# A change to a kernel

A Trainium2 kernel in raw Bass. Each change is traced through the code before it is run; then its result is given, and at the end why.

## The inputs

From the reference program:

~~~python
kernel_name = 'mk_flamingo_gated_d4_seqx_r8_97fbf6'
~~~

The reference program's inputs, by name, type and shape:

~~~text
x: float32 [2, 512, 128]
ctx_1024: float32 [2, 77, 128]
mask_1x1xSxS2_bk1: bool [1, 1, 512, 77]
mask_BxSx1_ik1: int32 [2, 512, 1]
g_xattn: float32 [4]
g_ffn: float32 [4]
L0_xattn_Wq: float32 [128, 128]
L0_xattn_Wk: float32 [128, 128]
L0_xattn_Wv: float32 [128, 128]
L0_xattn_Wp: float32 [128, 128]
L0_xattn_bp: float32 [128]
L0_xattn_lq1: float32 [4]
L0_xattn_lk1: float32 [4]
L0_xattn_lq2: float32 [4]
L0_xattn_lk2: float32 [4]
L0_xattn_subln_w: float32 [8]
L0_ffn_router_w: float32 [128, 8]
L0_ffn_w1: float32 [8, 128, 512]
L0_ffn_w2: float32 [8, 512, 128]
L1_xattn_Wq: float32 [128, 128]
L1_xattn_bq: float32 [128]
L1_xattn_Wk: float32 [128, 128]
L1_xattn_bk: float32 [128]
L1_xattn_Wv: float32 [128, 128]
L1_xattn_bv: float32 [128]
L1_xattn_Wo: float32 [128, 128]
L1_xattn_bo: float32 [128]
L1_ffn_W_r: float32 [128, 128]
L1_ffn_W_k: float32 [128, 128]
L1_ffn_W_v: float32 [128, 128]
L1_ffn_mu_r: float32 [128]
L1_ffn_mu_k: float32 [128]
L2_xattn_Wq: float32 [128, 128]
L2_xattn_bq: float32 [128]
L2_xattn_Wk: float32 [128, 128]
L2_xattn_bk: float32 [128]
L2_xattn_Wv: float32 [128, 128]
L2_xattn_bv: float32 [128]
L2_xattn_Wo: float32 [128, 128]
L2_xattn_bo: float32 [128]
L2_ffn_router_w: float32 [8, 128]
L2_ffn_router_bias: float32 [8]
L2_ffn_sw1: float32 [128, 256]
L2_ffn_sw3: float32 [128, 256]
L2_ffn_sw2: float32 [256, 128]
L2_ffn_ew1: float32 [8, 128, 128]
L2_ffn_ew2: float32 [8, 128, 128]
L3_xattn_Wq: float32 [128, 128]
L3_xattn_bq: float32 [128]
L3_xattn_Wk: float32 [128, 128]
L3_xattn_bk: float32 [128]
L3_xattn_Wv: float32 [128, 128]
L3_xattn_bv: float32 [128]
L3_xattn_Wo: float32 [128, 128]
L3_xattn_bo: float32 [128]
L3_ffn_mosa_router_w: float32 [128, 8]
L3_ffn_mosa_wqkv: float32 [128, 8, 192]
L3_ffn_mosa_wo: float32 [512, 128]
L3_ffn_dense_wqkv: float32 [128, 8, 192]
L3_ffn_dense_wo: float32 [512, 128]
~~~

## The kernel

This version passes the check below. Parts that the changes do not touch are left out, as marked.

~~~python
from contextlib import ExitStack
import numpy as np
import concourse.bass as bass
from concourse import mybir
F32 = mybir.dt.float32
I32 = mybir.dt.int32
U8 = mybir.dt.uint8
ALU = mybir.AluOpType
ACT = mybir.ActivationFunctionType
AX = mybir.AxisListType
D = 128
B = 2
T = 512
N = B * T
NT = N // 128
TB = T // 128
SK = 77
E = 8
CAP = N // E
F = 512
EPS = 1e-5
BIG = 3.0e38
NEG = -1.0e30
LAMBDA_INIT = 0.8 - 0.6 * float(np.exp(-0.3 * 4))
ATTN = [dict(layer=0, nsub=4, nh=8, scale=0.5),
        dict(layer=2, nsub=2, nh=8, scale=8 ** -0.5),
        dict(layer=3, nsub=2, nh=4, scale=128 ** -0.5)]
for _c in ATTN:
    _c["rows"] = _c["nh"] * SK
    _c["chunks"] = [(c, min(128, _c["rows"] - c)) for c in range(0, _c["rows"], 128)]
KBANK = [4, 7, 6]
VBANK = [(6, 6), (2, 4), (2, 3)]
NG = 3
GK = 3 * SK
CUT = 116
HEAD0 = ((0, 3), (3, 3), (6, 2))
WIDE0 = 32 * NG
def chunk0(g, c):
    return (c * CUT, min(CUT, GK - c * CUT))
PREFETCHED = (1, 5, 7)
def spread_bank(i, b):
    return {(7, 1): 4, (3, 1): 7, (4, 1): 7}.get((i, b), 2 * b + 1)
def centre_bank(i, b):
    if b and i in PREFETCHED:
        return 5
    return 6 if (i, b) in ((3, 1), (4, 1)) else 2 * b
NHD = 8
HP = 64
ROT = 32
SEL = T // 8
# ... lines 51 to 58 stand in the diff
NS = len(TURNS) * PAIRS
def tiles_done(n):
    r, i = divmod(n, len(TURNS))
    return TB * r + (1, 2, 4)[i]
RING = [("pair", 0), ("turn", 0), ("pair", 1)]
for _n in range(1, NS):
    RING.append(("turn", _n))
    if _n % 3 == 2 and _n // 3 + 2 < PAIRS:
        RING.append(("pair", _n // 3 + 2))
def ring_banks(kind, n):
    at = 2 * (RING.index((kind, n)) % 2)
    return slice(at, at + 2)
FILL = {1: (("values", 4), None, None),
        2: (("values", 5), None, None),
        3: (("values", 6), None, None),
        4: (("values", 7), None, ("spread", 0)),
        5: ((0, "columns"), None, None),
        6: ((0, "ranks"), None, None),
        7: (None, None, ("spread", 1)),
        8: ((0, "gather"), (0, "angles"), None),
        9: ((0, "slots"), (0, "swapped"), None),
        10: ((0, "qk"), (0, "v"), ("spread", 2)),
        11: ((0, "scores"), None, None),
        12: ((0, "weights"), (1, "gather"), None),
        13: ((0, "sums"), (1, "angles"), ("spread", 3)),
        14: ((0, "out0"), (0, "out1"), None),
        15: ((0, "y"), None, None),
        16: ((1, "slots"), (1, "swapped"), ("spread", 4)),
        17: ((1, "qk"), (1, "v"), None),
        18: ((1, "scores"), None, None),
        19: ((1, "weights"), None, ("spread", 5)),
        20: ((1, "sums"), None, None),
        21: ((1, "out0"), (1, "out1"), None),
        22: (None, None, ("spread", 6))}
SPARSE = [f for n in sorted(FILL) for f in FILL[n] if f and f[0] in range(B) and f[1] != "y"]
BANK7 = [("tokens", 1)] + [f for n in sorted(FILL) for f in FILL[n] if f] + [("spread", 7), (1, "y")]
def fill(n, k):
    return FILL.get(n, (None, None, None))[k]
TURNED_BANK = [None, (4, 5, 7, 5, 7)]
DVE_CHUNKS = [None, (0,)]
ROW_BANKS, MAX_BANK, SUM_BANK, KEY_BANKS = (0, 1), 2, 3, (4, 5, 6, 7)
NU3 = 4
FIRST = dict(query=8, q_placed=8, scores=16, max=16, max_turned=8, added=8, turned_scores=48, exps=48, weighed=8,
             o_placed=8, turned_sums=8, taken=8, turned=2, att_done=2, projected=2, y_placed=2)
def signals(c):
    return dict(wide=1, keys=1, k_placed=1, values=B, v_placed=B)
def copied(a, u, j):
    own, all_ = DVE_CHUNKS[a], range(len(ATTN[a]["chunks"]))
    mine = [k for k in all_ if (k in own) == (j in own)]
    name = "by_dve" if j in own else "by_act"
# ... lines 109 to 182 left out
def build(nc, A, out):
    with ExitStack() as ctx:
        sems = {}
        def S(name):
            if name not in sems:
                sems[name] = ctx.enter_context(nc.semaphore(name))
            return sems[name]
# ... lines 190 to 265 left out
        den = sb("den", [128, 4, T])
        den4 = den[0:32]
        oT = den[0:WIDE0, 0]
# ... lines 269 to 299 left out
        SW = [den[:, 2 * r:2 * r + 2] for r in range(2)]
# ... lines 301 to 334 left out
        def _(sp):
            for n, group in enumerate(loads):
                if n == lot["wm"]:
                    sp.wait_ge(S("x_ready_0"), 6)
                    sp.wait_ge(S("x_ready_1"), 6)
                if n == lot["ew1"]:
# ... lines 341 to 344 left out
                    sp.wait_ge(S("x_ready_0"), 1)
                    sp.wait_ge(S("x_ready_1"), 1)
# ... lines 347 to 378 left out
        def _(pe):
            def mm(o, l, r, start=True, stop=True):
                return nc.tensor.matmul(o, l, r, start=start, stop=stop, skip_group_check=True)
            def keep_clock(bank, *widths):
                for w in widths:
                    mm(PS[:, bank, 0:w], ident, cst[:, 0:w])
            def ln_centre(i, b):
                if i > 0:
                    pe.wait_ge(S(f"x_ready_{b}"), i)
                elif b == 0:
                    arrived(pe, "xT", "const")
                mm(PS[:, centre_bank(i, b), :], C("center"), xb[b]).then_inc(S(f"ln_centered_{b}"), 1)
            def ln_variance(i, b):
                pe.wait_ge(S(f"ln_sq_{b}"), i + 1)
                mm(PS[:, spread_bank(i, b), :], C("mean"), sq[:, b, :]).then_inc(S(f"ln_var_{b}"), 1)
            def layernorm(i):
                for part in (ln_centre, ln_variance):
# ... lines 396 to 417 left out
            def attention0():
                def query(u, bank):
# ... lines 420 to 464 left out
                def project(b):
                    pe.wait_ge(S("st_att_done"), b + 1)
                    mm(PS[:, 7, :], wa0[:, 3, :], att[:, b, :]).then_inc(S("st_projected"), 1)
                for b in range(B):
                    ln_centre(0, b)
                for b in range(B):
                    ln_variance(0, b)
# ... lines 472 to 483 left out
                query(0, 7)
# ... lines 485 to 489 left out
                query(1, 4)
                query(2, 5)
                pe.wait_ge(S("l0_v_placed"), 1)
                query(3, 6)
                query(4, 7)
                query(5, 3)
                scores(0, 1)
                pe.wait_ge(S("st_q_placed"), 2)
                query(6, 4)
                pe.wait_ge(S("st_q_placed"), 3)
                query(7, 5)
# ... lines 501 to 503 left out
                for u in range(NU):
# ... lines 505 to 516 left out
                    if u == 7:
                        project(0)
# ... lines 519 to 532 left out
                keep_clock(2, 512)
                pe.wait_ge(S("st_taken"), NU - 1)
                turn_sums(NU - 1)
                ln_centre(1, 0)
                keep_clock(2, 512)
                ln_variance(1, 0)
                keep_clock(2, 512, 512)
                turn(1)
                keep_clock(2, 512)
                project(1)
                keep_clock(2, 512, 512)
# ... lines 544 to 547 left out
            def scores2(u, tiles):
                c = ATTN[1]
                b, n = divmod(u, 2)
                if n == 0 and tiles[0] == 0:
                    pe.wait_ge(S("at_k_built"), 2 * (b + 1))
                    pe.wait_ge(S("at_q_placed"), 2 * (b + 1))
                if u + tiles[0] > 0:
                    pe.wait_ge(S("at_left"), TB * u + tiles[0])
                width = c["rows"] // 4
                for t in tiles:
                    for g in range(4):
                        strip = slice(32 * g, 32 * g + 32)
                        last = mm(PS[:, g, (t - tiles[0]) * width:(t - tiles[0]) * width + width],
                                  QA[strip, u, t * 128:(t + 1) * 128], KA[1][strip, b, n, :])
                last.then_inc(S("at_scores"), 1)
            def attention(a, i, w):
# ... lines 564 to 609 left out
                def project(b):
                    pe.wait_ge(s_("att_done"), b + 1)
                    mm(PS[:, 7, :], w[:, 3, :], att[:, b, :]).then_inc(s_("projected"), 1)
                def ending(b):
                    yield lambda: turn(b)
                    yield lambda: project(b)
# ... lines 616 to 619 left out
                for u in range(len(units)):
                    more = u + 1 < len(units)
                    if more:
                        scores2(u + 1, (0, 1))
# ... lines 624 to 628 left out
                    if more:
                        scores2(u + 1, (2, 3))
# ... lines 631 to 637 left out
                ln_centre(i + 1, 0)
                step()
                ln_variance(i + 1, 0)
# ... lines 641 to 643 left out
            def attention3():
                def query(u, bank):
# ... lines 646 to 699 left out
                def project(b):
# ... lines 701 to 704 left out
                query(0, 4)
                query(1, 5)
# ... lines 707 to 710 left out
                query(2, 6)
                scores(0, 1)
                query(3, SUM_BANK)
                turn_max(0)
                scores(1, 0)
                for u in range(NU3):
# ... lines 717 to 725 left out
                    if u == 3:
                        turn(0)
                        keep_clock(ROW_BANKS[0], 512)
                        project(0)
                    weigh(u)
                ln_centre(7, 0)
                turn_sums(NU3 - 1)
                ln_variance(7, 0)
                turn(1)
                keep_clock(KEY_BANKS[0], 512)
                project(1)
                pe.wait_ge(S("st_y_placed"), FIRST["y_placed"] + B)
            def moe():
                arrived(pe, "rw0")
                for b in range(B):
                    if b == 0:
                        ln_centre(1, 1)
                    else:
                        ln_variance(1, 1)
                        keep_clock(2, 512, 512)
# ... lines 746 to 754 left out
                keep_clock(0, 512)
# ... lines 756 to 804 left out
                        last = mm(PS[:, 6 + e % 2, 0:128], hid[:, e % 2, f * 128:(f + 1) * 128], w2[:, e, f, :],
                                  start=(f == 0), stop=(f == 3))
                    last.then_inc(S("moe_down"), 1)
                up(0)
                for e in range(E):
                    if e + 1 < E:
                        up(e + 1)
                    if e >= 1:
                        combine(e - 1, 0)
                    down(e)
                combine(E - 1, 0)
            def combine(e, b):
                pe.wait_ge(S("moe_eo"), e + 1)
                pe.wait_ge(S("moe_GT"), E * b + e + 1)
                mm(PS[:, 2 + b, :], eo[:, e, :], GC[b][e % 2], start=(e == 0), stop=(e == E - 1)).then_inc(S("moe_combined"), 1)
            def between():
                def lin_query(b):
                    pe.wait_ge(S(f"ln_h_{b}"), 3)
                    mm(PS[:, 4 + 2 * b, :], wa1[:, 0, :], h[b]).then_inc(S("between"), 1)
                def lin_sums(b):
                    pe.wait_ge(S("lin_kvs"), 2)
                    pe.wait_ge(S("lin_qf"), b + 1)
                    mm(PS[:, 2 * b + 1, :], kvs[:, 2 + b, :], qf[:, b, :]).then_inc(S("between"), 1)
                    mm(PS[:, 2 * b, :], kvs[:, b, :], qf[:, b, :]).then_inc(S("between"), 1)
                def lin_project(b):
                    pe.wait_ge(S("lin_att"), b + 1)
                    mm(PS[:, 4 + 2 * b, :], wa1[:, 3, :], att[:, b, :]).then_inc(S("between"), 1)
                def mixed(b, n, bank):
                    pe.wait_ge(S("wmix"), 4)
                    pe.wait_ge(S(f"ln_h_{b}"), 4)
                    mm(PS[:, bank, :], wmix[:, 2 * n, :], h[b], stop=False)
                    mm(PS[:, bank, :], wmix[:, 2 * n + 1, :], hp[:, b, 0:T], start=False).then_inc(S("between"), 1)
                def mix_values(b, bank):
                    pe.wait_ge(S("mix_k2"), b + 1)
                    mm(PS[:, bank, :], wf1[:, 2, :], att[:, b, :]).then_inc(S("between"), 1)
                combine(0, 1)
                combine(1, 1)
                ln_centre(2, 0)
                combine(2, 1)
                ln_variance(2, 0)
                combine(3, 1)
                combine(4, 1)
                lin_query(0)
                combine(5, 1)
                lin_sums(0)
                combine(6, 1)
                combine(7, 1)
                lin_project(0)
                ln_centre(2, 1)
# ... lines 854 to 879 stand in the diff
                query2(1, 1, 5)
            def experts():
                arrived(pe, "sw13", "sw2", "ew1", "ew2")
                def ups(n):
                    j, b = divmod(n, 2)
                    if n >= 2:
                        pe.wait_ge(S("ex_act"), n - 1)
                    if j < 2:
                        if n >= 2:
                            pe.wait_ge(S("ex_prod"), n - 1)
                        mm(PS[:, 2 + n % 2, :], sw13[:, 0, j * 128:(j + 1) * 128], h[b]).then_inc(S("ex_up"), 1)
                        mm(PS[:, 4 + n % 2, :], sw13[:, 1, j * 128:(j + 1) * 128], h[b]).then_inc(S("ex_gate"), 1)
                    else:
                        mm(PS[:, 2 + n % 2, :], ew1[:, j - 2, :], h[b]).then_inc(S("ex_up"), 1)
                def downs(n):
                    j, b = divmod(n, 2)
                    if j < 2:
                        pe.wait_ge(S("ex_prod"), n + 1)
                        mm(PS[:, b, :], sw2[:, j, :], PTB[:, n, :], start=(j == 0), stop=False).then_inc(S("ex_down"), 1)
                        return
                    pe.wait_ge(S("ex_act"), n + 1)
                    if n == 4:
                        pe.wait_ge(S("ex_prod"), 4)
                    if n == 6:
                        pe.wait_ge(S("ex_sig"), 1)
                    if n >= 8:
                        pe.wait_ge(S("ex_summed"), n - 7)
                    for t in range(TB):
                        last = mm(PS[:, 4 + n % 4, t * 128:(t + 1) * 128], PTB[:, 4 + n % 4, t * 128:(t + 1) * 128],
                                  ew2[:, j - 2, :])
                    last.then_inc(S("ex_routed"), 1)
                def logits(b):
                    for t in range(TB):
                        n = b * TB + t
                        last = mm(PS[:, 6, n * 8:n * 8 + 8], h[b][:, t * 128:(t + 1) * 128], rw0[:, 8:16])
                    return last
                pe.wait_ge(S("ln_h_0"), 6)
                ln_centre(5, 1)
                logits(0)
                ln_variance(5, 1)
                ups(0)
                pe.wait_ge(S("ln_h_1"), 6)
                logits(1).then_inc(S("ex_logits"), 1)
                for n in range(1, 21):
                    if n < 20:
                        ups(n)
                    downs(n - 1)
                for b in range(B):
                    pe.wait_ge(S("ex_summed"), 15 + b)
# ... lines 929 to 931 left out
            def final_layer():
# ... lines 933 to 1064 left out
                def bank7_free(f):
# ... lines 1066 to 1072 left out
                    elif before7[1] == "y":
                        pe.wait_ge(S("x_ready_0"), 8)
# ... lines 1075 to 1091 left out
                keep_clock(3, 512, 512)
# ... lines 1093 to 1095 left out
                ln_centre(7, 1)
                router(0)
                ln_variance(7, 1)
# ... lines 1099 to 1102 left out
                keep_clock(3, 512, 512)
# ... lines 1104 to 1136 left out
        def _(act):
            A_ = nc.scalar.activation
            link = Chain(act, "act_own")
            def ln_squares(i, b):
                act.wait_ge(S(f"ln_centered_{b}"), i + 1)
                A_(sq[:, b, :], PS[:, centre_bank(i, b), :], ACT.Square).then_inc(S(f"ln_sq_{b}"), 1)
            def ln_root(i, b):
                act.wait_ge(S(f"ln_var_{b}"), i + 1)
                link(A_(xc[:, b, :], PS[:, spread_bank(i, b), :], ACT.Ln, bias=C("eps")))
                A_(xc[:, b, :], xc[:, b, :], ACT.Exp, scale=-0.5).then_inc(S(f"ln_rstd_{b}"), 1)
            def norm(i, b):
                ln_squares(i, b)
                ln_root(i, b)
            def layernorm(i):
                for b in range(B):
                    ln_squares(i, b)
                for b in range(B):
                    ln_root(i, b)
# ... lines 1155 to 1171 left out
            def weights2(u, t):
                act.wait_ge(S("at_pool_diffs"), TB * u + t + 1)
                tile = WQS[u % 2][:, t, :]
                A_(tile, tile, ACT.Exp, scale=ATTN[1]["scale"]).then_inc(S("at_exps"), 1)
            def attention(a, i):
# ... lines 1177 to 1181 left out
                def project(b):
# ... lines 1183 to 1193 left out
                for u, (b, s) in enumerate(units):
# ... lines 1195 to 1197 left out
                    if more:
                        weights2(u + 1, 0)
                    copy(u, 3)
                    copy(u, 4)
                    if more:
                        for t in range(1, TB):
                            weights2(u + 1, t)
                    step()
                    if s == nsub - 1:
                        todo += [nothing]
                        todo += [lambda b=b: project(b)]
# ... lines 1209 to 1213 left out
            def attention3():
                def place(u, bank):
                    act.wait_ge(S("st_query"), FIRST["query"] + u + 1)
# ... lines 1217 to 1225 left out
                def project(b):
# ... lines 1227 to 1231 left out
                for u in range(NU3):
                    weights(u)
                    if u == 3:
                        project(0)
                    sums(u)
                norm(7, 0)
                project(1)
            def attention0():
# ... lines 1240 to 1252 left out
                def project(b):
                    act.wait_ge(S("st_projected"), b + 1)
                    A_(yb[:, b, :], PS[:, 7, :], ACT.Identity, bias=V("bp")).then_inc(S("st_y_placed"), 1)
                for b in range(B):
                    ln_squares(0, b)
# ... lines 1258 to 1260 left out
                for b in range(B):
                    ln_root(0, b)
# ... lines 1263 to 1269 left out
                for u in range(4 * B):
# ... lines 1271 to 1273 left out
                    if u > 0:
                        sums(u - 1)
                    weights(u, 1)
                    if u == 7:
                        project(0)
                sums(4 * B - 1)
                norm(1, 0)
                root(1)
                project(1)
            def moe():
                norm(1, 1)
                for b in range(B):
                    act.wait_ge(S("moe_logits"), b + 1)
                    nc.scalar.copy(htok[:, b * TB:(b + 1) * TB, :],
                                   PS[:, 4 + b, :].rearrange("p (t f) -> p t f", t=TB)).then_inc(S("moe_htok"), 1)
                act.wait_ge(S("moe_diff"), 1)
                A_(rt[:, 2, :], rt[:, 1, :], ACT.Exp).then_inc(S("moe_exp"), 1)
                context(1, "bk2", ACT.Identity, "bo2")
                act.wait_ge(S("lin_kv"), 1)
                nc.scalar.copy(vs[:], PS[0:SK, 6, 256:512].rearrange("p (b f) -> p b f", b=B))
                A_(kf[:], PS[0:SK, 6, 0:256].rearrange("p (b f) -> p b f", b=B), ACT.Relu, scale=8 ** -0.5).then_inc(S("lin_kf"), 1)
                act.preload_act_table_set(GELUS)
                act.wait_ge(S("lin_sum"), 1)
                nc.scalar.copy(kvs, PS[:, 6, :].rearrange("p (n f) -> p n f", n=2 * B)).then_inc(S("lin_kvs"), 1)
                context(2, "bk3", ACT.Tanh, "bo3")
                act.wait_ge(S("moe_slots"), 1)
                for k in range(2):
                    nc.scalar.copy(destb[:, k * 512:(k + 1) * 512], PS[:, 4 + k, :]).then_inc(S("moe_bcopied"), 1)
                act.wait_ge(S("moe_slots"), 2)
                for k in range(2):
                    nc.scalar.copy(gateb[:, k * 512:(k + 1) * 512], PS[:, 6 + k, :]).then_inc(S("moe_bcopied"), 1)
                for e in range(E):
                    act.wait_ge(S("moe_up"), e + 1)
                    if e >= 2:
                        act.wait_ge(S("moe_down"), e - 1)
                    A_(hid[:, e % 2, :], PS[:, 4 + e % 2, :], ACT.Gelu_apprx_tanh).then_inc(S("moe_gelu"), 1)
                act.preload_act_table_set(ROOTS)
            def between():
                def lin_shares(b):
                    act.wait_ge(S("between"), product("den", b))
                    link(A_(xc[:, b, :], PS[:, 2 * b + 1, :], ACT.Ln, bias=C("tiny")))
                    A_(xc[:, b, :], xc[:, b, :], ACT.Exp, scale=-1.0).then_inc(S("lin_rec"), 1)
                def lin_project(b):
                    act.wait_ge(S("between"), product("project", b))
                    A_(yb[:, b, :], PS[:, 4 + 2 * b, :], ACT.Identity, bias=V("bo1")).then_inc(S("lin_y"), 1)
                def mix_gate(b, bank):
                    act.wait_ge(S("between"), product("r", b))
                    A_(PTB[:, 4 + b, :], PS[:, bank, :], ACT.Tanh, scale=0.5).then_inc(S("mix_gate"), 1)
                norm(2, 0)
                lin_shares(0)
# ... lines 1324 to 1351 stand in the diff
                norm(5, 1)
                act.wait_ge(S("ex_logits"), 1)
                A_(rt[:, 0, :], PS[:, 6, 0:64], ACT.Sigmoid).then_inc(S("ex_sig"), 1)
                for n in range(20):
                    act.wait_ge(S("ex_up"), n + 1)
                    if 4 <= n < 8:
                        act.wait_ge(S("ex_prod"), n - 3)
                    elif n >= 8:
                        act.wait_ge(S("ex_routed"), n - 7)
                    A_(PTB[:, 4 + n % 4, :], PS[:, 2 + n % 2, :],
                       ACT.Silu if n < 4 else ACT.Gelu).then_inc(S("ex_act"), 1)
                act.preload_act_table_set(ROOTS)
            def final_layer():
                def pair(r):
                    if r >= 2:
                        act.wait_ge(S("d_scores"), 2 * TB * (r - 1))
                    at = ring_banks("pair", r).start
                    for j in range(2):
                        act.wait_ge(S("d_pair"), 2 * r + j + 1)
                        A_(QK[r % 2][:, j, :], PS[:, at + j, :], ACT.Copy,
                           scale=(HP ** -0.5, 1.0)[j]).then_inc(S("d_raw"), 1)
                def router(b):
                    act.wait_ge(S("sp_router"), b + 1)
                    nc.scalar.copy(wk[32 * b:32 * b + 8, :], PS[0:8, (7, 5)[b], :]).then_inc(S("sp_work"), 1)
                    act.wait_ge(S("sp_tokens"), b + 1)
                    nc.scalar.copy(htok[:, b * TB:(b + 1) * TB, :],
                                   PS[:, 6 + b, :].rearrange("p (t f) -> p t f", t=TB)).then_inc(S("sp_htok"), 1)
                def values(n, k, bank):
                    act.wait_ge(S("d_values"), k + 1)
                    nc.scalar.copy(VD[n], PS[:, bank, :]).then_inc(S("d_v_placed"), 1)
                def exps(n):
                    r, i = divmod(n, 3)
                    to = 0
                    if n >= 2:
                        act.wait_ge(S("d_groups"), n - 1)
                    if r >= 2 and i == 0:
                        act.wait_ge(S("d_wide"), r - 1)
                    act.wait_ge(S("d_max"), tiles_done(n))
                    for k, t in enumerate(TURNS[i]):
                        for z in range(2):
                            A_(PR[n % 2][:, z, to:to + (t + 1) * 128],
                               PS[:, ring_banks("turn", n).start + z, to:to + (t + 1) * 128], ACT.Exp,
                               bias=mxd[:, n % 2, k, z:z + 1],
                               accum_out=dend[:, r % 2, t, z:z + 1]).then_inc(S("d_exps"), 1)
                        to += (t + 1) * 128
                def turned(n):
                    act.wait_ge(S("d_groups"), n + 1)
                    if n >= 2:
                        act.wait_ge(S("d_weighed"), 2 * (n - 1))
                    width = 128 * sum(t + 1 for t in TURNS[n % 3])
# ... lines 1402 to 1463 left out
        def _(dve):
            link = Chain(dve, "dve_own")
            v = nc.vector
            def ln_scale(i, b):
                dve.wait_ge(S(f"ln_rstd_{b}"), i + 1)
                v.tensor_tensor(h[b], PS[:, centre_bank(i, b), :], xc[:, b, :], ALU.mult).then_inc(S(f"ln_h_{b}"), 1)
            def layernorm(i):
                for b in range(B):
                    ln_scale(i, b)
# ... lines 1473 to 1504 left out
            def masked2(u, t):
                n = TB * u + t
                tile = WQS[u % 2][:, t, :]
                m = mx[:, n % 2, :]
                dve.wait_ge(S("at_scores"), 2 * u + t // 2 + 1)
                v.tensor_tensor(tile.rearrange("p (g i k) -> p g i k", g=4, k=SK),
                                PS[:, 0:4, t % 2 * 154:t % 2 * 154 + 154].rearrange("p g (i k) -> p g i k", k=SK),
                                mbias[:, t, :].unsqueeze(1).unsqueeze(1).to_broadcast([128, 4, 2, SK]),
                                ALU.add).then_inc(S("at_left"), 1)
                dve.wait_ge(S("at_left"), n + 1)
                if n >= 2:
                    dve.wait_ge(S("at_pool_diffs"), n - 1)
                link(v.tensor_reduce(m, tile.rearrange("p (h k) -> p h k", k=SK), AX.X, ALU.max))
                v.tensor_scalar(m, m, 0.5 * NEG, None, ALU.max).then_inc(S("at_max_taken"), 1)
            def attention(a, i, layer):
# ... lines 1520 to 1548 left out
                for u, (b, s) in enumerate(units):
                    more = u + 1 < len(units)
                    if more:
                        masked2(u + 1, 0)
                    copy(u, 0)
                    if more:
                        for t in range(1, TB):
                            masked2(u + 1, t)
# ... lines 1557 to 1564 left out
                ln_scale(i + 1, 0)
                while todo:
                    step()
            def attention3():
# ... lines 1569 to 1612 left out
                ln_scale(7, 0)
                add(1)
            def attention0():
# ... lines 1616 to 1683 left out
                for b in range(B):
                    ln_scale(0, b)
# ... lines 1686 to 1724 left out
                ln_scale(1, 0)
# ... lines 1726 to 1735 left out
            def moe():
                ln_scale(1, 1)
# ... lines 1738 to 1768 left out
                                    ALU.is_equal).then_inc(S("moe_G"), 1)
                dve.wait_ge(S("moe_gathered"), NT)
                for k in range(2):
                    v.tensor_copy(ein[:, k * 512:(k + 1) * 512], PS[:, k, :]).then_inc(S("moe_ein"), 1)
                context(2)
                dve.wait_ge(S("moe_bcopied"), 4)
                for e in range(E):
                    place_tokens(e, 0)
                    dve.wait_ge(S("moe_down"), e + 1)
                    v.tensor_copy(eo[:, e, :], PS[:, 6 + e % 2, 0:128]).then_inc(S("moe_eo"), 1)
            def place_tokens(e, b):
                if e >= 2:
                    dve.wait_ge(S("moe_combined"), E * b + e - 1)
                v.tensor_scalar(GC[b][e % 2], destb[:, b * T:(b + 1) * T], C("slotid")[:, e:e + 1], None,
                                ALU.is_equal).then_inc(S("moe_GT"), 1)
            def between():
                def moe_add(b):
                    dve.wait_ge(S("moe_combined"), E * (b + 1))
                    link(v.tensor_tensor(yb[:, b, :], gateb[:, b * T:(b + 1) * T], PS[:, 2 + b, :], ALU.mult))
                    residual(b, 4)
                def lin_features(b):
                    dve.wait_ge(S("between"), product("query", b))
                    link(v.tensor_scalar(qf[:, b, :], PS[:, 4 + 2 * b, :], V("bq1"), 8 ** -0.5, ALU.add, ALU.mult))
                    v.tensor_scalar(qf[:, b, :], qf[:, b, :], 0.0, 1e-6, ALU.max, ALU.add).then_inc(S("lin_qf"), 1)
                def lin_divide(b):
                    dve.wait_ge(S("lin_rec"), b + 1)
                    dve.wait_ge(S("between"), product("num", b))
                    v.tensor_tensor(att[:, b, :], PS[:, 2 * b, :], xc[:, b, :], ALU.mult).then_inc(S("lin_att"), 1)
                def lin_add(b):
                    dve.wait_ge(S("lin_y"), b + 1)
                    residual(b, 1)
                def mix_square(b, bank):
                    dve.wait_ge(S("between"), product("k", b))
                    link(v.tensor_scalar(att[:, b, :], PS[:, bank, :], 0.0, None, ALU.max))
                    v.tensor_tensor(att[:, b, :], att[:, b, :], att[:, b, :], ALU.mult).then_inc(S("mix_k2"), 1)
                def mix_add(b, bank):
                    dve.wait_ge(S("between"), product("v", b))
                    dve.wait_ge(S("mix_gate"), b + 1)
                    link(v.scalar_tensor_tensor(yb[:, b, :], PTB[:, 4 + b, :], 1.0, PS[:, bank, :], ALU.add, ALU.mult))
                    v.scalar_tensor_tensor(xb[b], yb[:, b, :], small[:, 14:15], xb[b], ALU.mult,
                                           ALU.add).then_inc(S(f"x_ready_{b}"), 1)
                place_tokens(0, 1)
                place_tokens(1, 1)
                moe_add(0)
                for e in range(2, 6):
                    place_tokens(e, 1)
                ln_scale(2, 0)
                place_tokens(6, 1)
                lin_features(0)
                place_tokens(7, 1)
# ... lines 1819 to 1840 stand in the diff
                    dve.wait_ge(S("ex_sig"), 1)
                    link(v.tensor_tensor(rt[:, 1, :], rt[:, 0, :], V("rbias"), ALU.add))
                    first_max(rt[:, 1, :], rt[:, 2, :], rt[:, 5, :], r8t[:, 0, :])
                    link(v.scalar_tensor_tensor(rt[:, 1, :], rt[:, 2, :], NEG, rt[:, 1, :], ALU.mult, ALU.add))
                    first_max(rt[:, 1, :], rt[:, 3, :], rt[:, 5, :], r8t[:, 0, :])
                    link(v.tensor_tensor(rt[:, 2, :], rt[:, 2, :], rt[:, 3, :], ALU.add))
                    link(v.tensor_tensor(rt[:, 4, :], rt[:, 2, :], rt[:, 0, :], ALU.mult))
                    link(v.tensor_reduce(r8t[:, 1, :], v3(rt[:, 4, :]), AX.X, ALU.add))
                    link(v.tensor_scalar(r8t[:, 2, :], r8t[:, 1, :], 1e-9, None, ALU.add))
                    link(v.reciprocal(r8t[:, 3, :], r8t[:, 2, :]))
                    link(v.tensor_scalar(r8t[:, 4, :], r8t[:, 1, :], 1e-9, None, ALU.is_gt))
                    link(v.tensor_tensor(r8t[:, 3, :], r8t[:, 3, :], r8t[:, 4, :], ALU.mult))
                    link(v.tensor_scalar(r8t[:, 4, :], r8t[:, 4, :], -0.5, 0.5, ALU.mult, ALU.add))
                    link(v.tensor_tensor(v3(rt[:, 4, :]), v3(rt[:, 4, :]),
                                         r8t[:, 3, :].unsqueeze(2).to_broadcast([128, 8, 8]), ALU.mult))
                    link(v.tensor_tensor(v3(rt[:, 2, :]), v3(rt[:, 2, :]),
                                         r8t[:, 4, :].unsqueeze(2).to_broadcast([128, 8, 8]), ALU.mult))
                    v.tensor_tensor(rt[:, 9, :], rt[:, 4, :], rt[:, 2, :], ALU.add).then_inc(S("ex_comb"), 1)
                for n in range(4):
                    if n == 2:
                        routing()
                    dve.wait_ge(S("ex_act"), n + 1)
                    dve.wait_ge(S("ex_gate"), n + 1)
                    v.tensor_tensor(PTB[:, n, :], PTB[:, 4 + n, :], PS[:, 4 + n % 2, :],
                                    ALU.mult).then_inc(S("ex_prod"), 1)
                dve.wait_ge(S("ex_comb"), 1)
                for n in range(4, 20):
                    e, b = n // 2 - 2, n % 2
                    dve.wait_ge(S("ex_routed"), n - 3)
                    if e > 0:
                        dve.wait_ge(S("ex_summed"), n - 5)
                    for t in range(TB):
                        at = (b * TB + t) * 8 + e
                        part, total = PS[:, 4 + n % 4, t * 128:(t + 1) * 128], htok[:, b * TB + t, :]
                        if e == 0:
                            last = v.tensor_scalar(total, part, rt[:, 9, at:at + 1], None, ALU.mult)
                        else:
                            last = v.scalar_tensor_tensor(total, part, rt[:, 9, at:at + 1], total, ALU.mult, ALU.add)
                    last.then_inc(S("ex_summed"), 1)
                for b in range(B):
                    dve.wait_ge(S("ex_whole"), b + 1)
                    v.scalar_tensor_tensor(xb[b], PS[:, b, :], tg[:, 6:7], xb[b], ALU.mult,
                                           ALU.add).then_inc(S(f"x_ready_{b}"), 1)
            def final_layer():
                v.memset(wk, 0.0).then_inc(S("sp_cleared"), 1)
                def maxima(n):
                    r, i = divmod(n, 3)
                    dve.wait_ge(S("d_scores"), 2 * tiles_done(n))
                    both = PS[:, ring_banks("turn", n), :]
# ... lines 1890 to 2017 left out
                ln_scale(7, 1)
# ... lines 2019 to 2063 left out
        def _(pool):
# ... lines 2065 to 2105 left out
                    table = lambda name: C3(name).unsqueeze(1).to_broadcast([128, 2, T])
                    pool.wait_ge(S(f"d_moved_{r % 2}"), 64 * ((r + r % 2) // 2))
                    g.tensor_tensor(turned, turned, table("ropes"), ALU.mult).then_inc(S("d_roped"), 1)
                    g.tensor_tensor(qk, qk, table("ropec"), ALU.mult).then_inc(S("d_roped"), 1)
                    pool.wait_ge(S("d_roped"), 3 * r + 1)
                    g.tensor_tensor(qk, qk, turned, ALU.add).then_inc(S("d_roped"), 1)
                pool.wait_ge(S("pool_set"), POOL_SET["last"])
                first_keys()
                for r in range(1, PAIRS):
                    rope(r)
            g.memset(padded[:], 0.0).then_inc(S("bias_cleared"), 1)
            g.memset(hp[:, :, 0:1], 0.0).then_inc(S("pool_set"), 1)
            g.memset(VA0, 0.0).then_inc(S("pool_set"), 1)
            g.memset(mxn, 0.0).then_inc(S("pool_set"), 1)
            pool.wait_ge(S("pool_set"), 3)
            arrived(pool, "const")
            for b in range(B):
                for z in range(2):
                    g.tensor_copy(VA0[:, b, z, :, :, 24:27],
                                  C("vone0", CUT).rearrange("p (g c i) -> p g c i", g=NG, c=2)).then_inc(S("pool_set"), 1)
            g.iota(pool_iota[:], [[1, 1024]], base=0, channel_multiplier=0,
                   allow_small_or_imprecise_dtypes=True).then_inc(S("pool_set"), 1)
            for b in range(B):
                for z in range(2):
                    g.tensor_copy(va8[:, b, z, :, 64:72], C("vone8").rearrange("p (c n) -> p c n", n=8)).then_inc(S("pool_set"), 1)
            g.memset(va3[:], 0.0).then_inc(S("l3_set"), 1)
            pool.wait_ge(S("l3_set"), 1)
            g.memset(va3[:, :, :, 16:17], 1.0).then_inc(S("l3_set"), 1)
            pool.wait_ge(S("x_ready_0"), 1)
            pool.wait_ge(S("x_ready_1"), 1)
            g.memset(keys[:, 1024:2048], 0.0).then_inc(S("wide_cleared"), 1)
            widen(1)
            for b in range(B):
                build(b)
            pool.wait_ge(S("lin_kf"), 1)
            g.tensor_scalar(kf[:], kf[:], 1e-6, None, ALU.add).then_inc(S("lin_kf"), 1)
            widen(2)
            arrived(pool, "wf1", "cols")
            for n, mu in enumerate(("mur", "muk")):
                g.tensor_scalar(wmix[:, 2 * n, :], wf1[:, n, :], V(mu), None, ALU.mult).then_inc(S("wmix"), 1)
                g.tensor_scalar(wmix[:, 2 * n + 1, :], wf1[:, n, :], small[:, 6 + n:7 + n], None, ALU.mult).then_inc(S("wmix"), 1)
            pool.wait_ge(S("lin_kvs"), 1)
            g.tensor_tensor(kvs, kvs, C("block8").unsqueeze(1).to_broadcast([128, 2 * B, 128]),
                            ALU.mult).then_inc(S("lin_kvs"), 1)
            build3()
            arrived(pool, "maskq", "mask3")
            g.tensor_scalar(mbias[:], maskq[:], NEG, None, ALU.mult).then_inc(S("pool_set"), 1)
            g.tensor_copy(mask3f[:], mask3).then_inc(S("pool_set"), 1)
            for z in range(2):
# ... lines 2155 to 2162 stand in the diff
def layout(i):
    f = np.float32
    A = {}
    A["xT"] = i["x"].reshape(N, D).T
    c = i["ctx_1024"].transpose(2, 0, 1)
    A["ctx"] = np.tile(c, (1, 1, 8)).reshape(D, -1)
    def pack(*ws):
        return np.concatenate([w for w in ws], 1)
    for l, o in ((0, "Wp"), (1, "Wo"), (2, "Wo"), (3, "Wo")):
        A[f"wa{l}"] = pack(*(i[f"L{l}_xattn_{n}"].T for n in ("Wq", "Wk", "Wv", o)))
    A["wf1"] = pack(*(i[f"L1_ffn_{n}"].T for n in ("W_r", "W_k", "W_v")))
    A["rw0"] = pack(i["L0_ffn_router_w"], i["L2_ffn_router_w"].T, i["L3_ffn_mosa_router_w"])
    A["w1"] = i["L0_ffn_w1"].transpose(1, 0, 2).reshape(D, -1)
    A["w2"] = i["L0_ffn_w2"].reshape(E, 4, 128, D).transpose(2, 0, 1, 3).reshape(128, -1)
    A["sw13"] = pack(i["L2_ffn_sw1"], i["L2_ffn_sw3"])
    A["sw2"] = i["L2_ffn_sw2"].reshape(2, 128, D).transpose(1, 0, 2).reshape(128, -1)
    A["ew1"] = i["L2_ffn_ew1"].transpose(1, 0, 2).reshape(D, -1)
    A["ew2"] = i["L2_ffn_ew2"].transpose(1, 0, 2).reshape(128, -1)
    swapped = np.r_[ROT // 2:ROT, 0:ROT // 2]
    w = i["L3_ffn_dense_wqkv"]
    q, k, v = w[:, :, 0:HP], w[:, :, HP:2 * HP], w[:, :, 2 * HP:]
    parts = []
    for p in range(0, NHD, 2):
        parts += [q[:, p], q[:, p + 1], k[:, p], k[:, p + 1], q[:, p][:, swapped], q[:, p + 1][:, swapped],
                  k[:, p][:, swapped], k[:, p + 1][:, swapped]]
    A["wd"] = pack(*parts, v.reshape(D, -1))
    w = i["L3_ffn_mosa_wqkv"]
    q, k, v = w[:, :, 0:HP], w[:, :, HP:2 * HP], w[:, :, 2 * HP:]
    A["wm"] = pack(*(t for n in range(8) for t in (q[:, n], k[:, n], q[:, n][:, swapped], k[:, n][:, swapped], v[:, n])))
    A["wod"] = i["L3_ffn_dense_wo"].reshape(4, 128, D).transpose(1, 0, 2).reshape(128, -1)
    A["wom"] = i["L3_ffn_mosa_wo"].reshape(8, 64, D).transpose(1, 0, 2).reshape(64, -1)
    cols = np.zeros((128, COLS["_"]), f)
    def put(name, a):
        lo, hi = COLS[name]
        cols[:a.shape[0], lo:hi] = a
    put("g", np.tile(np.concatenate([i["g_xattn"], i["g_ffn"]])[None], (128, 1)))
    for n in ("lq1", "lk1", "lq2", "lk2"):
        put(n, np.tile(i["L0_xattn_" + n][None], (128, 1)))
    put("subln", np.tile(i["L0_xattn_subln_w"], 16)[:, None])
    for name, key in (("bp", "L0_xattn_bp"), ("bv2", "L2_xattn_bv"), ("bv3", "L3_xattn_bv"),
                      ("bo1", "L1_xattn_bo"), ("bo2", "L2_xattn_bo"), ("bo3", "L3_xattn_bo"),
                      ("bq1", "L1_xattn_bq"), ("mur", "L1_ffn_mu_r"), ("muk", "L1_ffn_mu_k")):
        put(name, i[key][:, None])
    for l in (2, 3):
        put(f"bq{l}", i[f"L{l}_xattn_bq"].reshape(2, 64).T)
        put(f"bk{l}", i[f"L{l}_xattn_bk"].reshape(2, 64).T)
    put("rbias", np.tile(i["L2_ffn_router_bias"][None], (128, 8)))
    A["cols"] = cols
    A["rows"] = np.concatenate([i["L1_xattn_bk"], i["L1_xattn_bv"]])[None]
# ... lines 2212 to 2228 left out
~~~

## The check

Each version is built for the chip and then run in the instruction-level simulator with its race detector on. The run must end, and the outputs must be finite and agree with the reference within bounds. A version can fail by a data race, a semaphore race, a deadlock, NaN or inf, wrong values, a read of memory that it has not written, or a refusal by the build. The simulator fills memory that was never written with NaN and refuses most reads of bytes that still belong to an earlier tile.

## Change 1, to the kernel above

~~~diff
--- before.py
+++ after.py
@@ -51,8 +51,8 @@
 def made(b, s):
     return SPARSE.index((b, s)) + 1
 PAIRS = B * NHD // 2
-BETWEEN = [("query", 0), ("den", 0), ("num", 0), ("project", 0), ("query", 1), ("k", 0), ("den", 1), ("num", 1),
-           ("r", 0), ("v", 0), ("project", 1), ("k", 1), ("r", 1), ("v", 1)]
+BETWEEN = [("query", 0), ("den", 0), ("num", 0), ("project", 0), ("k", 0), ("query", 1), ("r", 0), ("v", 0),
+           ("den", 1), ("num", 1), ("project", 1), ("k", 1), ("r", 1), ("v", 1)]
 def product(name, b):
     return BETWEEN.index((name, b)) + 1
 TURNS = [(3,), (2,), (0, 1)]
@@ -854,26 +854,26 @@
                 ln_centre(3, 0)
                 ln_variance(2, 1)
                 ln_variance(3, 0)
-                keep_clock(5, 512)
-                lin_query(1)
+                keep_clock(5, 512, 512)
                 arrived(pe, "wf1")
                 mixed(0, 1, 4)
-                lin_sums(1)
+                lin_query(1)
                 mixed(0, 0, 0)
                 mix_values(0, 1)
+                lin_sums(1)
+                ln_centre(4, 0)
                 lin_project(1)
-                ln_centre(4, 0)
-                ln_centre(3, 1)
                 ln_variance(4, 0)
-                ln_variance(3, 1)
                 pe.wait_ge(S("at_k_placed"), 1)
                 query2(0, 0, 4)
                 query2(0, 1, 5)
+                ln_centre(3, 1)
+                scores2(0, (0, 1))
+                ln_variance(3, 1)
+                scores2(0, (2, 3))
                 mixed(1, 1, 6)
-                scores2(0, (0, 1))
                 mixed(1, 0, 7)
                 mix_values(1, 4)
-                scores2(0, (2, 3))
                 ln_centre(4, 1)
                 ln_variance(4, 1)
                 query2(1, 0, 4)
@@ -1324,28 +1324,28 @@
                 lin_project(0)
                 ln_squares(2, 1)
                 ln_squares(3, 0)
+                ln_root(3, 0)
                 ln_root(2, 1)
-                ln_root(3, 0)
-                lin_shares(1)
                 act.preload_act_table_set(TANHS)
                 mix_gate(0, 0)
                 act.preload_act_table_set(ROOTS)
+                lin_shares(1)
+                ln_squares(4, 0)
+                ln_root(4, 0)
                 lin_project(1)
-                ln_squares(4, 0)
-                ln_squares(3, 1)
-                ln_root(4, 0)
-                ln_root(3, 1)
                 place2(0, 0, 4)
                 place2(0, 1, 5)
+                ln_squares(3, 1)
+                ln_root(3, 1)
                 act.preload_act_table_set(TANHS)
-                mix_gate(1, 7)
                 weights2(0, 0)
                 weights2(0, 1)
+                mix_gate(1, 7)
+                weights2(0, 2)
+                weights2(0, 3)
                 ln_squares(4, 1)
                 act.preload_act_table_set(ROOTS)
                 ln_root(4, 1)
-                weights2(0, 2)
-                weights2(0, 3)
                 place2(1, 0, 4)
                 place2(1, 1, 5)
             def experts():
@@ -1819,22 +1819,22 @@
                 lin_divide(0)
                 moe_add(1)
                 lin_add(0)
+                ln_scale(3, 0)
                 ln_scale(2, 1)
-                ln_scale(3, 0)
+                mix_square(0, 4)
                 lin_features(1)
-                mix_square(0, 4)
+                mix_add(0, 1)
                 lin_divide(1)
-                mix_add(0, 1)
+                ln_scale(4, 0)
                 lin_add(1)
-                ln_scale(4, 0)
-                ln_scale(3, 1)
-                mix_square(1, 6)
                 masked2(0, 0)
                 masked2(0, 1)
+                ln_scale(3, 1)
+                masked2(0, 2)
+                mix_square(1, 6)
+                masked2(0, 3)
                 mix_add(1, 4)
-                masked2(0, 2)
                 ln_scale(4, 1)
-                masked2(0, 3)
             def experts():
                 ln_scale(5, 1)
                 def routing():
@@ -2155,8 +2155,7 @@
                 pool.wait_ge(S("pool_set"), POOL_SET["mask3"] + z)
                 g.memset(den[64 * z + ROT:64 * z + 64], 0.0).then_inc(S("pool_set"), 1)
             pool.wait_ge(S("pool_set"), POOL_SET["last"])
-            pool.wait_ge(S("x_ready_0"), 4)
-            pool.wait_ge(S("x_ready_1"), 4)
+            pool.wait_ge(S("x_ready_0"), 2)
             g.memset(mxn3, 0.0).then_inc(S("l3_set"), 1)
             differences()
             final_layer()
~~~

### Trace

1. Hunks in order.
 - BETWEEN: renumbers the waits on semaphore `between`.
 - PE `between()`: reorders products on banks 0-7; `scores2(0, ...)` now precedes `mixed(1, ...)`; one more `keep_clock(5, 512)`.
 - ACT: reorders roots, shares, gates, `place2` and `weights2`; touches xc, sq, yb and PTB.
 - DVE: reorders scales, features, `masked2` and mix steps.
 - Pool: the waits for 4 on both `x_ready` semaphores become `x_ready_0 >= 2`, before `memset(mxn3)`.

2. Do the indices match PE's issue order? Products 1-4 are unchanged. PE then issues mixed(0,1,4)=k0 at 5, lin_query(1) at 6, mixed(0,0,0)=r0 at 7, mix_values(0,1)=v0 at 8, lin_sums(1) den 9 and num 10, lin_project(1) 11, k1 12, r1 13, v1 14. The list gives the same numbers. Matmuls complete in program order, as the Trainium skill's TensorE page states, so each count names one product.

3. Banks for batch 0.
 - k0 in bank 4 replaces project 0. `mixed` waits `ln_h_0 >= 4`, from ln_scale(3,0), which follows lin_add(0) and its `lin_y` wait.
 - r0 in bank 0 replaces centre (3,0), read by that ln_scale.
 - v0 in bank 1 replaces spread (3,0), read by ln_root(3,0) before `ln_rstd_0`.
 - ln_centre(4,0) rewrites bank 0 after `x_ready_0 >= 4`. mix_add(0,1) supplies it, having waited for mix_gate and v0, so bank 1 is free too.

4. Banks for batch 1.
 - lin_sums(1) writes 3 and 2. It waits `lin_qf >= 2`, and lin_features(1) follows ln_scale(2,1), the reader of bank 2; bank 3's root reader fed that scale.
 - Project 1 in bank 6 follows the feature read.
 - ln_centre(3,1) in bank 6 waits `x_ready_1 >= 3`, after ACT read project 1.
 - k1 and r1 in 6 and 7 wait `ln_h_1 >= 4`, after centre and spread (3,1) were read.
 - v1 in bank 4 comes after scores2 waited `at_q_placed >= 2`, hence after place2(0,0,4).
 - ln_centre(4,1) in 6 and its spread in 7 wait for `x_ready_1` 4, after k1 and r1 were read.

5. Could scores2 overwrite live data in banks 0-3? Its wait for two placed queries follows ACT's place2 calls. ACT read bank 3 in lin_shares(1) and bank 1 in ln_root(4,0) earlier. The bodies of query2 and place2 are hidden; if query2 waits for `ln_h_0` 5, ln_scale(4,0) has read bank 0, and lin_divide(1), ahead of it on DVE, has read bank 2. For tiles 2 and 3, `at_left >= 2` protects the overwritten columns.

6. SBUF reuse. xc[:,1] goes from root (2,1) to ln_scale, then lin_shares after `lin_qf` 2, then lin_divide, then root (3,1) after `x_ready_1` 3. att[:,1] is read by lin_project(1), and mix_square(1,6) waits for product 12. h[0] is rewritten by ln_scale(4,0) after mix_add(0). PTB[:,4] and PTB[:,5] are separate.

7. Is there a wait cycle in the first half? ACT's ln_root(3,0), then ln_root(2,1), have PE variances already issued; DVE scales in that order. mix_square(0) needs 5, which needs only `ln_h_0` and wmix. Features(1) needs 6, mix_gate(0) needs 7, mix_add(0) needs 8. PE then passes lin_sums(1); lin_shares(1) and lin_divide(1) follow, PE projects, ACT's ln_root(4,0) follows. No edge points back.

8. Second half. ln_centre(3,1) and scores for tiles 0,1 precede ln_variance(3,1). DVE runs masked2(0,0),(0,1), freeing PE's second scores. masked2(0,2) has n=2 and waits `at_pool_diffs >= 1`; masked2(0,3) waits 2. These now precede mix_add(1), which makes `x_ready_1` 4, so the old Pool wait would have closed a cycle. The new `x_ready_0 >= 2` is met by moe_add(0). weights2(0,1) then passes, gate(1) gets 13, weights2(0,2) needs diffs 3 and weights2(0,3) diffs 4, both fed before mix_add(1). No cycle.

9. Does the earlier `memset(mxn3)` hit live bytes? Its allocation is omitted. Pool already waited for both `x_ready` at 1, so attention0 is finished, and now for batch 0's MoE sum. No printed line shows a later user of those bytes. Aliases of WQS and QA are likewise hidden.

10. ACT tables: lin_shares(1) moved behind the ROOTS preload; Exp runs under TANHS as it did for weights2(0,0). Operand forms are unchanged.

11. No fault was found. The riskiest access is Pool's early mxn3 write, covered in print only by `x_ready_0 >= 2` and the earlier waits for 1. The forecast is a pass, with the hidden aliases as the remaining doubt.

Verdict before the run: it passes the check (chance of passing: 77 in 100).

### Result

The version passed the check. It also gave the right result on a Trainium2 chip.

## Why change 1 passed

A near version deadlocked:

~~~text
DeadlockException: Deadlock detected!
simulate(): machine quiescent with 54 timeline(s) still parked — deadlock:
  core 0 I-2736: parked on SemWait { wait: SyncWait { sync_type: semaphore, id: 245, ant_name: Some("at_pool_diffs"), wait_mode: sem_ge_imm, wait_value: Some(1), wait_reg: None }, receive_overhead_ns: 8 }
  core 0 I-3615: parked on SemWait { wait: SyncWait { sync_type: semaphore, id: 245, ant_name: Some("at_pool_diffs"), wait_mode: sem_ge_imm, wait_value: Some(1), wait_reg: None }, receive_overhead_ns: 7 }
[cut]
~~~

From that version to this one:

~~~diff
--- before.py
+++ after.py
@@ -2156,6 +2156,5 @@
                 g.memset(den[64 * z + ROT:64 * z + 64], 0.0).then_inc(S("pool_set"), 1)
             pool.wait_ge(S("pool_set"), POOL_SET["last"])
-            pool.wait_ge(S("x_ready_0"), 4)
-            pool.wait_ge(S("x_ready_1"), 4)
+            pool.wait_ge(S("x_ready_0"), 2)
             g.memset(mxn3, 0.0).then_inc(S("l3_set"), 1)
             differences()
~~~

The easiest place to break is the loop through Pool. In the new DVE order `masked2(0, 2)` has n = 2 and waits for `at_pool_diffs` >= 1 before `mix_add(1, 4)` can run. In the new ACT order `weights2(0, 0)` waits for the same 1 before `mix_gate(1, 7)`, whose result `mix_add(1, 4)` needs. By the trace's count that `mix_add` brings `x_ready_1` to 4.

With `pool.wait_ge(S("x_ready_1"), 4)` ahead of `differences()`, Pool waits for DVE while DVE and ACT wait for Pool. The near version's message shows two instructions parked on `at_pool_diffs` with value 1. They are likely these two; the message names no engines, and the body of `differences()` is left out.

The new line `pool.wait_ge(S("x_ready_0"), 2)` depends only on batch 0's MoE residual, `moe_add(0)`, issued long before. The old kernel kept `mix_gate(1, 7)` before `weights2(0, 0)`, and `mix_add(1, 4)` before `masked2(0, 2)`, so waiting for 4 was harmless there. The deciding rule comes from the code's wait graph: a wait must not depend on work queued behind its own result. The message confirms the stall.

The trace in hindsight. Step 8 decided it: it placed `masked2(0, 2)` ahead of the fourth `x_ready_1` increment and named the cycle that the old Pool wait would have closed.

Step 7 is false where it says product 5 "needs only `ln_h_0` and wmix": `arrived(pe, "wf1")` also stands before it on PE, along with earlier variance waits. No cycle follows from that.

Step 5's "if query2 waits", step 8's link from `differences()` to the counts and from `moe_add(0)` to `x_ready_0`, and step 9's aliases of mxn3, WQS and QA rested on left-out lines. The simulator pass settles these for the checker. The chip run shows a right result only for that run.

To carry over. When work is moved ahead of a semaphore's producer on in-order queues, recheck every wait on other engines that guards the moved work's inputs. Here the Pool wait before `differences()` had to stop depending on `mix_add(1, 4)`.
